# A change to a kernel

A Trainium2 kernel in raw Bass. Each change is traced through the code before it is run; then its result is given, and at the end why.

## The inputs

The reference program's inputs, by name, type and shape:

~~~text
x: float32 [2, 2048, 512]
ctx_1024: float32 [2, 77, 512]
mask_BxS2_ff1: float32 [2, 77]
g_xattn: float32 [2]
g_ffn: float32 [2]
L0_xattn_Wq: float32 [512, 512]
L0_xattn_bq: float32 [512]
L0_xattn_Wk: float32 [512, 512]
L0_xattn_bk: float32 [512]
L0_xattn_Wv: float32 [512, 512]
L0_xattn_bv: float32 [512]
L0_xattn_Wo: float32 [512, 512]
L0_xattn_bo: float32 [512]
L0_ffn_rhs: float32 [512, 512]
L1_xattn_Wq: float32 [1024, 512]
L1_xattn_Wk: float32 [1024, 512]
L1_xattn_Wv: float32 [1024, 512]
L1_xattn_Wo: float32 [512, 1024]
L1_xattn_bo: float32 [512]
L1_ffn_prototypes: float32 [32, 512]
L1_ffn_B: float32 [32, 16, 512]
L1_ffn_A: float32 [32, 512, 16]
L1_ffn_bias: float32 [32, 512]
L1_ffn_temp: float32 []
~~~

## The kernel

This version passes the check below. Parts that the changes do not touch are left out, as marked.

~~~python
from contextlib import ExitStack
import concourse.bass as bass
from concourse import mybir
P = 128
D = 512
FT = D // P
B, T = 2, 2048
TILES = B * T // P
PER_B = T // P
HEADS = 16
KEYS = 77
HK = HEADS * KEYS
# ... lines 13 to 15 left out
PROTOS, RANK = 32, 16
# ... lines 17 to 24 left out
QSC = 2.0 ** -19
OSC = 2.0 ** -14
HS = 2.0 ** 6
WTS = 2.0 ** 5
SLOTS = 6
# ... lines 30 to 32 left out
AX = mybir.AxisListType.X
# ... lines 34 to 38 left out
def build(nc, x, ctx_in, mask, g_xattn, g_ffn, Wq0, bq0, Wk0, bk0, Wv0, bv0, Wo0, bo0, rhs,
          Wq1, Wk1, Wv1, Wo1, bo1, protos, Bw, Aw, biasw, temp, out):
    with ExitStack() as ctx:
        def sb(name, shape, dt=F32):
            return ctx.enter_context(nc.sbuf_tensor(name, shape, dt))
        def sem(name):
            return ctx.enter_context(nc.semaphore(name))
        PS = ctx.enter_context(nc.psum_tensor("PS", [P, 8, 512], F32))
# ... lines 47 to 89 left out
        rests = [None, arena(HK), None]
# ... lines 91 to 101 left out
        rests[2] = arena(D)
# ... lines 103 to 111 left out
        WT = f32kf[:, 2048:2048 + 2 * D].rearrange("p (u f n) -> p u f n", u=2, f=FT)
# ... lines 113 to 129 left out
        rests[0] = f32kf[:, FT * D + kw + vw:FT * D + kw + vw + HK]
# ... lines 131 to 143 left out
        praw = f32kf[:, 7424:7424 + D]
        ident = sb("ident", [P, P])
        sel16 = sb("sel16", [P, P], BF16)
        ones32 = sb("ones32", [P, P])
        e80 = sb("e80", [P, P])
        iota32 = sb("iota32", [P, PROTOS])
        gates = sb("gates", [P, 4])
        tinv = sb("tinv", [P, 1])
        magic = sb("magic", [P, 2])
        half = sb("half", [P, 2])
        mone = sb("mone", [P, 1])
        bias_q = sb("bias_q", [P, 3, 4])
        mk = sb("mk", [P, B, KEYS])
        amx = sb("amx", [P, 6, 8])
        amr = sb("amr", [P, 6, 8])
        amxe = sb("amxe", [P, 4])
        amre = sb("amre", [P, 4])
        sc = sb("sc", [P, 16])
        st = sb("st", [P, 2, 2, 6])
        mv = sb("mv", [P, 2, 2, 2])
        rstd = sb("rstd", [P, 2, 2, 3])
        mx = sb("mx", [P, 2, HEADS])
        smx = sb("smx", [P, 2, 3, HEADS])
        lsb = sb("lsb", [P, 2, 4])
        rt = sb("rt", [P, 2, PROTOS])
        m8 = sb("m8", [P, 8])
        i8 = sb("i8", [P, 8], U32)
        rw = sb("rw", [P, 16])
        x2 = sb("x2", [P, 2])
        oh = sb("oh", [P, 2, PROTOS])
        wt = sb("wt", [P, PROTOS])
        tg = sb("tg", [P, 8])
        def scores_bank(k):
            return PS[:, S_BANK + k, 0:BANK_HEADS[k] * KEYS]
        def by_head(ap):
            return ap.rearrange("p (h k) -> p h k", k=KEYS)
        def scores_parts():
            two = PS[:, S_BANK:S_BANK + 2, 0:6 * KEYS].rearrange("p b (h k) -> p b h k", k=KEYS)
            return [(two, slice(0, 12 * KEYS), slice(0, 12), (2, 6)),
                    (by_head(PS[:, S_BANK + 2, 0:4 * KEYS]), slice(12 * KEYS, HK), slice(12, 16), (4,))]
        def cut(ap, shape):
            return ap.rearrange("p (a b) -> p a b", a=shape[0]) if len(shape) == 2 else ap
        KBlk = [KB.rearrange("p (j b k) -> p j b k", j=tiles_of(l), b=B) for l in range(2)]
        VBlk = VB.rearrange("p (j c) -> p j c", j=8)
        VTl = VT.rearrange("p (j b k) -> p j b k", j=8, b=B)
        s_const = sem("consts_made")
        s_constv = sem("scalar_inputs_used")
        s_x = [sem(f"x_loaded_in_{name}_steps") for name in ("even", "odd")]
        s_hi = sem("weights0_hi")
        s_v_turned = sem("values0_turned")
        s_v_hi = sem("values0_hi")
        s_v_lo = sem("values0_lo")
        s_small = sem("small_inputs_loaded")
        s_ctx = sem("context_loaded")
        s_slot = [sem(f"chunk_slot{i}_loaded") for i in range(SLOTS)]
        s_wq = sem("wq_loaded")
        s_early = sem("experts_loaded")
        s_praw = sem("prototypes_loaded")
        s_bo = sem("bo_loaded")
        s_zero = sem("setup_zeroed")
        s_pad = sem("probs_padded")
        s_cT_ps = sem("context_turned")
        s_cT = sem("context_turned_copied")
        s_turn = sem("chunk_turned")
        s_turned = sem("chunk_turned_copied")
        s_kv_ps = sem("kv_projected")
        s_kv = sem("kv_copied")
        s_am = sem("absmax_per_partition")
        s_amr = sem("absmax_over_partitions")
        s_ame = sem("expert_absmax_per_partition")
        s_amre = sem("expert_absmax_over_partitions")
        s_sc = sem("scales_step")
        s_scale = sem("scales_ready")
        s_escale = sem("expert_scales_ready")
        s_kf_ps = sem("folded_keys_product")
        s_kfh = sem("folded_keys_hi")
        s_kfl = sem("folded_keys_lo")
        s_vb = sem("value_window_filled")
        s_vw_ps = sem("folded_values_product")
        s_vwh = sem("folded_values_hi")
# ... lines 224 to 229 stand in the diff
        s_rq = sem("rhs_step")
        s_pr_ps = sem("prototypes_turned")
        s_pr = sem("prototypes_step")
        s_p2_ps = sem("prototype_norms")
        s_dw = sem("expert_weights_hi")
        s_dwl = sem("expert_weights_lo")
        s_gate = sem("gates_ready")
        L = {}
        for name in ("stats", "mean_var", "var_eps", "rstd", "ln", "ln_hi", "ln_lo", "x_T", "scores", "max",
                     "shifted", "exp", "sum", "inv_sum", "probs", "probs_hi", "probs_lo", "p_T_hi", "p_T_lo", "attn_out",
                     "x_attn", "f_stats", "f_mean_var", "f_var_eps", "f_rstd", "f_ln", "absmax", "lhs_scale",
                     "lhs_inv", "quant", "quant_int", "q_T", "ffn0_out", "ffn0_scaled", "x_ffn0",
                     "q", "q_hi", "q_lo", "pv", "pv_hi", "pv_lo", "scaled_inv", "ln_bias", "f_ln_bias", "quant_scaled", "quant_round", "ffn0_col",
                     "sq_sum", "d_hi", "d_lo", "d_T", "hidden", "dots", "dist_a", "dist_b", "best", "best_at",
                     "route", "gap", "gap_exp", "weighted", "h_hi", "w_hi", "h_lo", "w_lo", "h_T", "ffn1_out",
                     "x_ffn1", "stored"):
            L[name] = sem(name)
        def chunk_list(layer):
            n = tiles_of(layer)
            by_rows = ((Wk0, Wv0, Wq0), (Wk1, Wv1))[layer]
            wo = (Wo0, Wo1)[layer]
            src = [w[P * j:P * j + P, :] for w in by_rows for j in range(n)]
            src += [wo[:, P * j:P * j + P].rearrange("(q p) c -> p q c", p=P) for j in range(n)]
            return src
        chunks0 = 4 * tiles_of(0)
        n_exp = 2 * FT
        first_kv = 2 * tiles_of(0)
        first_link = 9
        units = B * FT
        x_first = 4
        VALUE_BANKS = 5
        LN_AT = B * ROWT - 5
        def values_bank(v):
            return 8 - VALUE_BANKS + v % VALUE_BANKS
        x_rows = x.rearrange("b (t p) d -> p (b t) d", p=P)
        def setup0():
            J, hpt = tiles_of(0), per_tile(0)
            dhd = P // hpt
            chunks = chunk_list(0)
            n_kv = 2 * J
            with nc.Block() as block:
                @block.sync
                def _(sp):
                    sp.dma_start(craw[0:KEYS], ctx_in.rearrange("b k d -> k b d")).then_inc(s_ctx, 16)
                    for c, src in enumerate(chunks):
                        if c >= SLOTS:
                            sp.wait_ge(s_turn, c - SLOTS + 1)
                        dst = ring[:, c % SLOTS, :]
                        if c >= n_kv + J:
                            dst = dst.rearrange("p (q c) -> p q c", q=FT)
                        sp.dma_start(dst, src).then_inc(s_slot[c % SLOTS], 16)
                        if c in (n_kv + J - 1, len(chunks) - 1):
                            k = c // (len(chunks) - 1)
                            tiles = slice(x_first * k, x_first * k + x_first)
                            sp.dma_start(X[:, tiles, :], x_rows[:, tiles, :]).then_inc(s_x[k], 16)
                    sp.dma_start(rraw, rhs.rearrange("(f p) o -> p f o", p=P)).then_inc(s_rhs, 16)
                    sp.wait_ge(L["ln_lo"], 1)
                    sp.dma_start_transpose(xT.rearrange("p w f t -> p (w f) t"),
                                           xs.rearrange("p w d -> p (w d)")).then_inc(L["x_T"], 16)
                @block.gpsimd
                def _(pool):
                    pool.memset(ident[:], 0.0).then_inc(s_const, 1)
                    pool.memset(e80[:], 0.0).then_inc(s_const, 1)
                    pool.memset(sel16[:], 0.0).then_inc(s_const, 1)
                    pool.wait_ge(s_const, 3)
                    pool.affine_select(out=ident[:], in_=ident[:], compare_op=ALU.not_equal, fill=1.0, base=0,
                                       pattern=[[-1, P]], channel_multiplier=1)
                    pool.affine_select(out=e80[:], in_=e80[:], compare_op=ALU.not_equal, fill=1.0,
                                       base=-(HK % P), pattern=[[1, P]], channel_multiplier=P).then_inc(s_const, 1)
                    pool.memset(amx[:], 0.0)
                    pool.memset(amxe[:], 0.0)
                    pool.memset(KB, 0.0).then_inc(s_zero, 1)
                    pool.memset(V0, 0.0).then_inc(s_zero, 1)
                    pool.memset(ones32[:], 1.0)
                    pool.memset(magic[:, 0:1], MAGIC)
                    pool.memset(magic[:, 1:2], -MAGIC)
                    pool.memset(half[:, 0:1], -0.5)
                    pool.memset(half[:, 1:2], 0.5)
                    pool.memset(mone[:], -1.0)
                    pool.iota(iota32[:], [[1, PROTOS]], base=0, channel_multiplier=0,
                              allow_small_or_imprecise_dtypes=True).then_inc(s_zero, 1)
                    pool.wait_ge(s_zero, 3)
                    pool.wait_ge(L["mean_var"], 1)
                    pool.tensor_scalar(rstd[:, 0, 0, 0:1], mv[:, 0, 0, 1:2], EPS, None, ALU.add).then_inc(L["var_eps"], 1)
                    pool.wait_ge(L["var_eps"], 1)
                    pool.tensor_tensor(rstd[:, 0, 0, 1:2], rstd[:, 0, 0, 0:1], half[:, 0:1],
                                       ALU.pow).then_inc(L["rstd"], 1)
                    pool.wait_ge(L["rstd"], 1)
                    pool.tensor_scalar(rstd[:, 0, 0, 2:3], mv[:, 0, 0, 0:1], rstd[:, 0, 0, 1:2], -1.0, ALU.mult,
                                       ALU.mult).then_inc(L["ln_bias"], 1)
                    pool.wait_ge(L["ln_bias"], 1)
                    pool.wait_ge(s_am, 1)
                    pool.partition_all_reduce(amr[:].rearrange("p a b -> p (a b)"), amx[:].rearrange("p a b -> p (a b)"),
                                              P, RMAX).then_inc(s_amr, 1)
                    pool.wait_ge(s_amr, 1)
                    for n in range(2):
                        for item in range(3):
                            row_rest(pool, item, n)
                @block.scalar
                def _(act):
                    act.dma_start(tg[:, 0:2], g_xattn.partition_broadcast(P)).then_inc(s_small, 16)
                    act.dma_start(tg[:, 2:4], g_ffn.partition_broadcast(P)).then_inc(s_small, 16)
                    act.dma_start(tg[:, 4:5], temp.partition_broadcast(P)).then_inc(s_small, 16)
                    act.dma_start(mk[32:33], mask.rearrange("(a b) k -> a b k", a=1)).then_inc(s_small, 16)
                    for k, vec in enumerate((bq0, bk0, bv0)):
                        act.dma_start(bias_q[:, k, :], vec.rearrange("(j p) -> p j", p=P),
                                      allow_slow_non_contiguous=True).then_inc(s_small, 16)
                    act.dma_start(BO, bo0.partition_broadcast(P)).then_inc(s_bo, 16)
                    act.wait_ge(s_small, 16 * 7)
                    act.activation(gates[:], tg[:, 0:4], ACT.Tanh).then_inc(s_gate, 1)
                    act.wait_ge(s_cT_ps, 1)
                    act.copy(cT, PS[:, 0:2, 0:2 * B * KEYS].rearrange("p a (f k) -> p a f k", f=2)).then_inc(s_cT, 1)
                    for c in range(len(chunks)):
                        act.wait_ge(s_turn, c + 1)
                        src = PS[:, G6 + c % 2, :]
                        if 2 <= c < n_kv:
                            act.wait_ge(s_kv_ps, c - 1)
                        if c < n_kv:
                            dst = WT[:, c % 2].rearrange("p f n -> p (f n)")
                        else:
                            dst = WQT0[:, c - n_kv] if c < n_kv + J else WOT0[:, c - n_kv - J]
                        act.copy(dst, src).then_inc(s_turned, 1)
                    act.wait_ge(L["ln_bias"], 1)
                    act.activation(xn, X[:, 0, :], ACT.Identity, bias=rstd[:, 0, 0, 2:3],
                                   scale=rstd[:, 0, 0, 1:2]).then_inc(L["ln"], 1)
                    act.wait_ge(L["ln"], 1)
                    act.activation(xs[:, 0], xn, ACT.Copy, scale=XS).then_inc(L["ln_hi"], 1)
                    act.wait_ge(s_scale, 1)
                    for n, (halves16, raw, k) in enumerate(weights0):
                        act.activation(halves16[:, 0], raw, ACT.Copy, scale=sc[:, k:k + 1]).then_inc(s_hi, 1)
                        if n == 1:
                            for item in range(3):
                                row_piece(act, item, 0)
                    for n, group in enumerate(groups_v):
                        act.wait_ge(s_v_turned, n + 1)
# ... lines 365 to 372 stand in the diff
                def _(pe):
                    def turn(c):
                        pe.wait_ge(s_slot[c % SLOTS], 16 * (c // SLOTS + 1))
                        if c >= 2:
                            pe.wait_ge(s_turned, c - 1)
                        for q in range(FT):
                            mm = pe.transpose(PS[:, G6 + c % 2, P * q:P * q + P], ring[:, c % SLOTS, P * q:P * q + P],
                                              ident[:])
                        mm.then_inc(s_turn, 1)
                    def project(c):
                        pe.wait_ge(s_turned, c + 1)
                        if c >= 2:
                            pe.wait_ge(s_kv, c - 1)
                        for f in range(FT):
                            mm = pe.matmul(PS[:, 4 + c % 2, 0:B * KEYS], WT[:, c % 2, f, :], cT[:, f, :],
                                           start=(f == 0), stop=(f == FT - 1))
                        mm.then_inc(s_kv_ps, 1)
                    pe.wait_ge(s_const, 4)
                    pe.wait_ge(s_ctx, 16)
                    for b in range(B):
                        for f in range(FT):
                            mm = pe.transpose(PS[:, f // 2, B * KEYS * (f % 2) + KEYS * b:B * KEYS * (f % 2) + KEYS * b + KEYS],
                                              craw[0:KEYS, b, P * f:P * f + P], ident[0:KEYS, 0:KEYS])
                    mm.then_inc(s_cT_ps, 1)
                    turn(0)
                    pe.wait_ge(s_cT, 1)
                    for c in range(len(chunks)):
                        if c + 1 < len(chunks):
                            turn(c + 1)
                        if c < n_kv:
                            project(c)
                    pe.wait_ge(s_kv, n_kv)
                    for b in range(B):
                        for p in range(HEADS // 2):
                            j, r = divmod(2 * p, hpt)
                            mm = pe.matmul(PS[:, 3 * b + p // 3, 2 * KEYS * (p % 3):2 * KEYS * (p % 3) + 2 * KEYS],
                                           bias_q[:, 0, j:j + 1].to_broadcast([P, P]),
                                           KBlk[0][:, j, b, KEYS * r:KEYS * r + 2 * KEYS], start=True, stop=True)
                        mm.then_inc(s_row_ps, 1)
                    pe.wait_ge(s_turned, len(chunks))
                    for n, group in enumerate(groups_v):
                        if n >= 2:
                            pe.wait_ge(s_v_lo, n - 1)
                        for m, (b, j, i) in enumerate(group):
                            c = 512 * (FT * b + j) + P * (i - first_row_tile(0, j))
                            mm = pe.transpose(PS[:, G6 + n % 2, P * m:P * m + P], V0[:, c:c + P], ident[:])
                        mm.then_inc(s_v_turned, 1)
                @block.vector
                def _(dve):
                    done = [0]
                    def link(ins):
                        done[0] += 1
                        ins.then_inc(s_sc, 1)
                        dve.wait_ge(s_sc, done[0])
                    def largest(kind, j, src):
                        return dve.tensor_reduce(amx[:, kind, j:j + 1], src, AX, ALU.max, apply_absolute_value=True)
                    def lo_half(n):
                        halves16, raw, k = weights0[n]
                        dve.wait_ge(s_hi, n + 1)
                        dve.scalar_tensor_tensor(halves16[:, 1], raw, sc[:, k:k + 1], halves16[:, 0], ALU.mult,
                                                 ALU.subtract)
                    dve.wait_ge(s_const, 4)
                    for q in range(0, P, 32):
                        dve.memset(sel16[q:q + 1, :], 1.0)
                    dve.wait_ge(s_zero, 2)
                    dve.wait_ge(s_small, 16 * 7)
                    dve.tensor_reduce(amx[:, 5, 0:2], bias_q[:, 1:3, :], AX, ALU.max, apply_absolute_value=True)
                    for c in range(n_kv):
                        dve.wait_ge(s_kv_ps, c + 1)
                        j = c % J
                        src = PS[:, 4 + c % 2, 0:B * KEYS]
                        largest(1 + c // J, j, src)
                        src = src.rearrange("p (b k) -> p b k", b=B)
                        off = 0 if c < J else hpt * KEYS * j - P * first_row_tile(0, j)
                        block_of = KBlk[0] if c < J else V0.rearrange("p (b j c) -> p j b c", b=B, j=J)
                        for r in range(hpt):
                            rows = slice(dhd * r, dhd * r + dhd)
                            ins = dve.tensor_scalar(block_of[rows, j, :, off + KEYS * r:off + KEYS * r + KEYS], src[rows],
                                                    bias_q[rows, 1 + c // J, j:j + 1], None, ALU.add)
                        ins.then_inc(s_kv, 1)
                    dve.wait_ge(s_x[0], 16)
                    dve.bn_stats(st[:, 0, 0, :], X[:, 0, :]).then_inc(L["stats"], 1)
                    dve.wait_ge(L["stats"], 1)
                    dve.bn_aggr(mv[:, 0, 0, :], st[:, 0, 0, :]).then_inc(L["mean_var"], 1)
                    for c in range(2 * J):
                        dve.wait_ge(s_turned, n_kv + c + 1)
                        ins = largest(0, c, WQT0[:, c]) if c < J else largest(3, c - J, WOT0[:, c - J])
                    ins.then_inc(s_am, 1)
                    dve.wait_ge(s_amr, 1)
                    link(dve.tensor_reduce(sc[:, 4:8], amr[:, 0:4], AX, ALU.max))
                    link(dve.tensor_tensor(sc[:, 5:7], sc[:, 5:7], amr[:, 5, 0:2], ALU.add))
                    link(dve.tensor_scalar(sc[:, 4:8], sc[:, 4:8], TINY, None, ALU.max))
                    link(dve.reciprocal(sc[:, 8:12], sc[:, 4:8]))
                    link(dve.tensor_scalar(sc[:, 8:12], sc[:, 8:12], WS, None, ALU.mult))
                    dve.scalar_tensor_tensor(sc[:, 2:3], sc[:, 4:5], float(dhd) ** -0.5 / (XS * QSC * WS * WS), sc[:, 5:6],
                                             ALU.mult, ALU.mult)
                    dve.scalar_tensor_tensor(sc[:, 12:13], sc[:, 8:9], XS * QSC, sc[:, 9:10], ALU.mult, ALU.mult)
                    dve.wait_ge(s_gate, 1)
                    link(dve.scalar_tensor_tensor(sc[:, 3:4], sc[:, 6:7], 1.0 / (PSC * OSC * WS * WS), sc[:, 7:8],
                                                  ALU.mult, ALU.mult))
                    dve.tensor_scalar(sc[:, 3:4], sc[:, 3:4], gates[:, 0:1], None, ALU.mult)
                    dve.scalar_tensor_tensor(sc[:, 13:14], sc[:, 10:11], PSC * OSC, sc[:, 11:12], ALU.mult,
# ... lines 475 to 490 stand in the diff
                    dve.reciprocal(tinv[:], tg[:, 5:6])
        def row_terms(item, rows):
            if item == 2:
                return [(BO[rows], slice(0, D), False)]
            return [(PS[rows, 3 * item:3 * item + 2, 0:6 * KEYS], slice(0, 12 * KEYS), True),
                    (PS[rows, 3 * item + 2, 0:4 * KEYS], slice(12 * KEYS, HK), False)]
        def row_of(item):
            return row[:, item, :] if item < 2 else rowbo
        def halves(ap, two):
            return ap.rearrange("p (a k) -> p a k", a=2) if two else ap
        def row_piece(act, item, n):
            dst = row_of(item)
            rows = slice((0, 64, 96)[n], P)
            if n == 0:
                if item < 2:
                    act.wait_ge(s_row_ps, item + 1)
                else:
# ... lines 508 to 525 stand in the diff
            dst = row_of(item)
            dve.wait_ge(s_row[item], 1)
            if item == 2:
                dve.memset(dst[32:33], 0.0)
            else:
                dve.tensor_scalar(by_head(dst[32:33]), mk[32:33, item:item + 1, :].to_broadcast([1, HEADS, KEYS]),
                                  1.0, NEG, ALU.not_equal, ALU.mult)
        def rhs_absmax(dve):
            dve.wait_ge(s_rhs, 16)
            dve.tensor_reduce(rabs, rraw.rearrange("p f o -> p o f"), AX, ALU.max,
                              apply_absolute_value=True).then_inc(s_rmax, 1)
        def rhs_scales(dve):
            dve.wait_ge(s_rmaxr, 1)
            dve.tensor_scalar(cg, cg, TINY, 1.0 / INT8_MAX, ALU.max, ALU.mult).then_inc(s_rq, 1)
            dve.wait_ge(s_rq, 1)
            dve.reciprocal(rabs, cg).then_inc(s_rq, 1)
            dve.wait_ge(s_rq, 2)
            dve.tensor_scalar(cg, cg, gates[:, 2:3], None, ALU.mult)
            dve.tensor_tensor(rraw, rraw, rabs.unsqueeze(1).to_broadcast([P, FT, D]), ALU.mult).then_inc(s_rq, 1)
        def quantise_rhs(dve):
            dve.wait_ge(s_rq, 3)
            dve.tensor_scalar(rraw, rraw, MAGIC, MAGIC + INT8_MAX, ALU.add, ALU.min).then_inc(s_rq, 1)
            dve.wait_ge(s_rq, 4)
            dve.tensor_scalar(rq, rraw, MAGIC - INT8_MAX, -MAGIC, ALU.max, ALU.add).then_inc(s_rq, 1)
        def setup1():
            J, hpt = tiles_of(1), per_tile(1)
            dhd = P // hpt
            chunks = chunk_list(1)
            n_kv = 2 * J
            l0 = chunks0
            e0 = chunks0
            a0 = e0 + n_exp
            turned_all = a0 + len(chunks)
            kv0 = first_kv
            n0 = TILES
            scaling = float(dhd) ** -0.5
            with nc.Block() as block:
                @block.sync
                def _(sp):
                    sp.dma_start(craw[0:KEYS], ctx_in.rearrange("b k d -> k b d")).then_inc(s_ctx, 16)
                    for c, src in enumerate(chunks):
                        if c >= SLOTS:
                            sp.wait_ge(s_turn, a0 + c - SLOTS + 1)
                        dst = ring[:, (l0 + c) % SLOTS, :]
                        if c >= n_kv:
                            dst = dst.rearrange("p (q c) -> p q c", q=FT)
                        sp.dma_start(dst, src).then_inc(s_slot[(l0 + c) % SLOTS], 16)
                    sp.wait_ge(L["ln_lo"], n0 + 1)
                    sp.dma_start_transpose(xT.rearrange("p w f t -> p (w f) t"),
                                           xs.rearrange("p w d -> p (w d)")).then_inc(L["x_T"], 16)
                @block.gpsimd
                def _(pool):
                    pool.memset(BO, 0.0)
                    pool.memset(KB, 0.0).then_inc(s_zero, 1)
                    pool.memset(VB, 0.0).then_inc(s_zero, 1)
                    pool.wait_ge(s_zero, 5)
                    def fill_window(b, j):
                        off = hpt * KEYS * j - P * first_row_tile(1, j)
                        for r in range(hpt):
                            rows = slice(dhd * r, dhd * r + dhd)
                            last = pool.tensor_copy(VBlk[rows, j, off + KEYS * r:off + KEYS * r + KEYS],
                                                    VTl[rows, j, b, :])
                        last.then_inc(s_vb, 1)
                    for j in range(J):
                        if j == 0:
                            pool.wait_ge(s_ame, 1)
                            pool.partition_all_reduce(amre[:], amxe[:], P, RMAX).then_inc(s_amre, 1)
                            pool.wait_ge(s_amre, 1)
                        pool.wait_ge(s_kv, kv0 + J + j + 1)
                        fill_window(0, j)
                    pool.wait_ge(s_vb, J)
                    for n, kinds in enumerate((slice(0, 2), slice(2, 5))):
                        pool.wait_ge(s_am, n + 2)
                        pool.partition_all_reduce(amr[:, kinds].rearrange("p a b -> p (a b)"),
                                                  amx[:, kinds].rearrange("p a b -> p (a b)"),
                                                  P, RMAX).then_inc(s_amr, 1)
                        pool.wait_ge(s_amr, n + 2)
                    for j in range(J):
                        pool.wait_ge(s_vw_ps, last_row_tile(1, j) + 1)
                        fill_window(1, j)
# ... lines 606 to 615 left out
                def _(act):
                    act.dma_start(praw[0:PROTOS, :], protos).then_inc(s_praw, 16)
                    for c in range(n_exp):
                        act.wait_ge(s_turn, e0 + c + 1)
                        dst = (btf if c < FT else adf)[:, :, P * (c % FT):P * (c % FT) + P]
                        act.copy(dst, PS[:, G6 + c % 2, :].rearrange("p (f n) -> p f n", f=FT)).then_inc(s_turned, 1)
# ... lines 622 to 627 left out
                    act.dma_start(BO[0:1, :], bo1.rearrange("(a d) -> a d", a=1)).then_inc(s_bo, 16)
                    for c in range(len(chunks)):
                        act.wait_ge(s_turn, a0 + c + 1)
                        src = PS[:, G6 + c % 2, :]
                        if c < n_kv:
                            if c >= 2:
                                act.wait_ge(s_kv_ps, kv0 + c - 1)
                            act.copy(WT[:, c % 2].rearrange("p f n -> p (f n)"), src).then_inc(s_turned, 1)
                        else:
                            act.copy(WOT[:, c - n_kv, :], src).then_inc(s_turned, 1)
                        if 10 <= c < 13:
                            if c == 10:
                                act.wait_ge(s_escale, 1)
                            dst, raw, k = ((bt, btf, 8), (ad, adf, 9), (pw, ptf, 10))[c - 10]
                            act.activation(dst[:, 0], raw, ACT.Copy, scale=sc[:, k:k + 1]).then_inc(s_dw, 1)
                        if c == 13:
                            rows = slice(0, 3 * PROTOS)
                            act.activation(bs[rows], bsf[rows], ACT.Copy, scale=sc[rows, 14:15]).then_inc(s_dw, 1)
                    act.wait_ge(s_scale, 2)
                    act.wait_ge(s_dwl, 1)
                    for u in range(units):
# ... lines 649 to 651 left out
                        act.activation(Kf[:, b, 0, f, 0:12 * KEYS].rearrange("p (a k) -> p a k", a=2),
                                       PS[:, k0:k0 + 2, 0:6 * KEYS], ACT.Copy, scale=sc[:, 0:1]).then_inc(s_kfh, 1)
                        act.activation(Kf[:, b, 0, f, 12 * KEYS:HK], PS[:, k0 + 2, 0:4 * KEYS], ACT.Copy,
                                       scale=sc[:, 0:1]).then_inc(s_kfh, 1)
                    act.wait_ge(s_scale, 3)
                    for v in range(B * ROWT):
                        b, i = divmod(v, ROWT)
                        act.wait_ge(s_vw_ps, v + 1)
                        act.activation(Vw[:, b, 0, i, :], PS[:, values_bank(v), :], ACT.Copy,
                                       scale=sc[:, 1:2]).then_inc(s_vwh, 1)
                        if v == LN_AT + 2:
                            act.wait_ge(L["ln_bias"], n0 + 1)
                            act.activation(xn, X[:, 0, :], ACT.Identity, bias=rstd[:, 0, 0, 2:3],
                                           scale=rstd[:, 0, 0, 1:2]).then_inc(L["ln"], 1)
                            act.wait_ge(L["ln"], n0 + 1)
                            act.activation(xs[:, 0], xn, ACT.Copy, scale=XS).then_inc(L["ln_hi"], 1)
                @block.tensor
                def _(pe):
                    def turn(c, src):
                        if a0 + c >= 2:
                            pe.wait_ge(s_turned, a0 + c - 1)
                        for q in range(FT):
                            mm = pe.transpose(PS[:, G6 + c % 2, P * q:P * q + P], src[:, P * q:P * q + P], ident[:])
# ... lines 675 to 727 left out
                    def score_row(b):
# ... lines 729 to 735 left out
                        mm.then_inc(s_row_ps, 1)
                    pe.wait_ge(s_bo, 32)
# ... lines 738 to 753 left out
                def _(dve):
                    done = [first_link]
                    def link(ins):
                        done[0] += 1
                        ins.then_inc(s_sc, 1)
                        dve.wait_ge(s_sc, done[0])
                    def largest(kind, j, src):
                        return dve.tensor_reduce(amx[:, kind, j:j + 1], src, AX, ALU.max, apply_absolute_value=True)
                    dve.wait_ge(s_zero, 4)
                    prototypes(dve)
                    for c in range(n_kv):
                        dve.wait_ge(s_kv_ps, kv0 + c + 1)
                        j = c % J
                        src = PS[:, 4 + c % 2, 0:B * KEYS].rearrange("p (b k) -> p b k", b=B)
                        if c >= J:
                            dst = VTl[:, j]
                            ins = dve.tensor_copy(dst, src)
                        else:
                            for r in range(hpt):
                                rows = slice(dhd * r, dhd * r + dhd)
                                dst = KBlk[1][rows, j, :, KEYS * r:KEYS * r + KEYS]
                                ins = dve.tensor_copy(dst, src[rows])
                        ins.then_inc(s_kv, 1)
# ... lines 777 to 779 left out
                        else:
# ... lines 781 to 783 left out
                            ins = largest(0, j, wqn[:, j, :])
                            if j == J - 1:
                                ins.then_inc(s_am, 1)
# ... lines 787 to 794 left out
                    dve.tensor_scalar(sc[:, 2:3], sc[:, 2:3], scaling / (WS * XS), None, ALU.mult).then_inc(s_scale, 1)
                    for u in range(units):
# ... lines 797 to 810 left out
                        if u == 3:
                            dve.wait_ge(s_bo, 32)
                            dve.tensor_reduce(amx[:, 4, 0:1], BO, AX, ALU.max, apply_absolute_value=True).then_inc(s_am, 1)
                        if u == 5:
# ... lines 815 to 822 left out
                            dve.tensor_scalar(sc[:, 3:4], sc[:, 3:4], 1.0 / (WS * PSC), gates[:, 1:2],
                                              ALU.mult, ALU.mult).then_inc(s_scale, 1)
# ... lines 825 to 842 left out
        def expert_weights(dve, link, c):
            if c in (2, 3, 4, 5):
# ... lines 845 to 849 left out
                ins = dve.tensor_reduce(amxe[0:raw.shape[0], c - 2:c - 1], raw, AX, ALU.max,
                                        apply_absolute_value=True)
                if c == 5:
                    ins.then_inc(s_ame, 1)
# ... lines 854 to 864 left out
            if 12 <= c < 15:
                dst, src, k = ((bt, btf, 8), (ad, adf, 9), (pw, ptf, 10))[c - 12]
                dve.wait_ge(s_dw, c - 11)
                ins = dve.scalar_tensor_tensor(dst[:, 1].rearrange("p f n -> p (f n)"), src.rearrange("p f n -> p (f n)"),
                                               sc[:, k:k + 1], dst[:, 0].rearrange("p f n -> p (f n)"), ALU.mult,
                                               ALU.subtract)
            if c == 15:
                lo = slice(PROTOS, 2 * PROTOS)
# ... lines 873 to 876 left out
        def loop(layer):
# ... lines 878 to 924 left out
            with nc.Block() as block:
                @block.gpsimd
                def _(pool):
# ... lines 928 to 953 left out
                    def route(at):
                        n = [0]
                        def link(ins):
                            n[0] += 1
                            ins.then_inc(L["route"], 1)
# ... lines 959 to 1004 left out
                def _(act):
                    def layernorm(at, k, stage, dst, used):
# ... lines 1007 to 1009 left out
                        act.activation(dst, X[:, at.n, :], ACT.Identity, bias=rstd[:, k, at.u, 2:3],
                                       scale=rstd[:, k, at.u, 1:2]).then_inc(L[stage + "ln"], 1)
                    def ln_hi(at):
                        after(act, "ln", at)
                        after(act, "x_T", at, back=1, per=16)
                        act.activation(xs[:, 0], xn, ACT.Copy, scale=XS).then_inc(L["ln_hi"], 1)
# ... lines 1016 to 1019 left out
                    def exponentials(at):
                        after(act, "shifted", at)
                        act.activation(PROB[at.u], PROB[at.u], ACT.Exp, scale=sc[:, 2:3]).then_inc(L["exp"], 1)
                    def quant_scaled(at):
                        after(act, "lhs_inv", at)
                        after(act, "quant_int", at, back=1)
                        act.activation(xq, xf, ACT.Copy, scale=lsb[:, at.u, 2:3]).then_inc(L["quant_scaled"], 1)
# ... lines 1027 to 1032 left out
                    def q_hi(at):
                        after(act, "scores", at, back=1)
                        after(act, "q", at)
                        act.activation(qT16[:, 0].rearrange("p j t -> p (j t)"), QT, ACT.Copy,
                                       scale=QSC).then_inc(L["q_hi"], 1)
                    def pv_hi(at):
                        after(act, "attn_out", at, back=1)
                        after(act, "pv", at)
                        act.activation(oT16[:, 0].rearrange("p j t -> p (j t)"), OT, ACT.Copy,
                                       scale=OSC).then_inc(L["pv_hi"], 1)
                    def scale_ffn0(at):
                        after(act, "x_ffn0", at, back=1)
                        after(act, "ffn0_out", at)
                        act.activation(dq, FFN0, ACT.Copy, scale=lsb[:, at.u, 1:2]).then_inc(L["ffn0_scaled"], 1)
                    def gap_exp(at):
                        after(act, "gap", at)
                        act.activation(rw[:, 7:8], rw[:, 6:7], ACT.Exp, scale=tinv[:, 0:1]).then_inc(L["gap_exp"], 1)
                    def h_hi(at):
# ... lines 1051 to 1053 left out
                        act.activation(hs[:, 2 * D:2 * D + 2 * PROTOS].rearrange("p (c n) -> p c n", c=2),
                                       wt[:].unsqueeze(1).to_broadcast([P, 2, PROTOS]), ACT.Copy,
                                       scale=WTS).then_inc(L["w_hi"], 1)
                    def d_hi(at):
                        after(act, "f_ln", at)
                        after(act, "d_T", at, back=1, per=16)
                        act.activation(ds[:, 0], xf, ACT.Copy, scale=XS).then_inc(L["d_hi"], 1)
# ... lines 1061 to 1233 left out
                def _(dve):
                    def statistics(at, k, stage, src):
                        if src:
                            after(dve, src, at, alone=True)
# ... lines 1238 to 1254 left out
                    def shift_scores(at):
                        after(dve, "scores", at)
                        for src, cols, heads, shape in scores_parts():
                            ins = dve.tensor_reduce(cut(mx[:, at.u, heads], shape), src, AX, ALU.max)
                        ins.then_inc(L["max"], 1)
                        after(dve, "max", at)
                        after(dve, "probs_lo", at, back=PROB_BUFS)
                        for src, cols, heads, shape in scores_parts():
                            o = PROB[at.u][:, cols]
# ... lines 1264 to 1266 left out
                            ins = dve.tensor_tensor(o, src, m, ALU.subtract)
                        ins.then_inc(L["shifted"], 1)
# ... lines 1269 to 1299 left out
                    def h_lo(at):
# ... lines 1301 to 1303 left out
                        hi, lo = (slice(2 * D + k * PROTOS, 2 * D + (k + 1) * PROTOS) for k in (1, 2))
# ... lines 1305 to 1378 left out
                def _(sp):
                    def turn(out, halves, name):
                        sp.dma_start_transpose(out, halves).then_inc(L[name], 16)
# ... lines 1382 to 1459 left out
~~~

## The check

Each version is built for the chip and then run in the instruction-level simulator with its race detector on. The run must end, and the outputs must be finite and agree with the reference within bounds. A version can fail by a data race, a semaphore race, a deadlock, NaN or inf, wrong values, a read of memory that it has not written, or a refusal by the build. The simulator fills memory that was never written with NaN and refuses most reads of bytes that still belong to an earlier tile.

## Change 1, to the kernel above

~~~diff
--- before.py
+++ after.py
@@ -224,6 +224,7 @@
         s_vwl = sem("folded_values_lo")
         s_row_ps = sem("score_row_product")
         s_row = [sem(f"row{i}_step") for i in range(3)]
+        s_row_whole = sem("whole_rows")
         s_rhs = sem("rhs_loaded")
         s_rmax = sem("rhs_absmax")
         s_rmaxr = sem("rhs_absmax_over_partitions")
@@ -365,8 +366,8 @@
                         act.activation(V16[:, 0, 4 * n:4 * n + len(group), :].rearrange("p n d -> p (n d)"),
                                        PS[:, G6 + n % 2, 0:P * len(group)], ACT.Copy,
                                        scale=sc[:, 10:11]).then_inc(s_v_hi, 1)
-                    for item in range(3):
-                        row_piece(act, item, 1)
+                        if 2 <= n < 5:
+                            row_piece(act, n - 2, 1)
                     for item in range(3):
                         row_piece(act, item, 2)
                 @block.tensor
@@ -475,16 +476,18 @@
                                              ALU.mult).then_inc(s_scale, 1)
                     dve.wait_ge(L["ln_hi"], 1)
                     dve.scalar_tensor_tensor(xs[:, 1], xn, XS, xs[:, 0], ALU.mult, ALU.subtract).then_inc(L["ln_lo"], 1)
+                    for item in range(3):
+                        row_whole(dve, item)
                     lo_half(0)
                     lo_half(1)
+                    for item in range(3):
+                        row_mask(dve, item)
                     lo_half(2)
                     for n, group in enumerate(groups_v):
                         dve.wait_ge(s_v_hi, n + 1)
                         lo, hi = (V16[:, w, 4 * n:4 * n + len(group), :].rearrange("p n d -> p (n d)") for w in (1, 0))
                         dve.scalar_tensor_tensor(lo, PS[:, G6 + n % 2, 0:P * len(group)], sc[:, 10:11], hi, ALU.mult,
                                                  ALU.subtract).then_inc(s_v_lo, 1)
-                    for item in range(3):
-                        row_mask(dve, item)
                     link(dve.tensor_scalar(tg[:, 5:6], tg[:, 4:5], -1.0, None, ALU.mult))
                     link(dve.tensor_tensor(tg[:, 5:6], tg[:, 5:6], tg[:, 4:5], ALU.max))
                     link(dve.tensor_scalar(tg[:, 5:6], tg[:, 5:6], 0.1, None, ALU.max))
@@ -508,18 +511,25 @@
                     act.wait_ge(s_bo, 16)
                 k = 12 + item // 2
                 for src, cols, two in row_terms(item, rows):
-                    act.activation(halves(dst[:, cols], two), src, ACT.Copy, scale=sc[:, k:k + 1])
-                rows = slice(64, P)
-                for src, cols, two in row_terms(item, rows):
-                    ins = act.activation(halves(rests[item][rows, cols], two), src, ACT.Copy, scale=sc[rows, k:k + 1])
+                    ins = act.activation(halves(dst[:, cols], two), src, ACT.Copy, scale=sc[:, k:k + 1])
             else:
                 act.wait_ge(s_row[item], 2 * n)
                 ins = act.copy(dst[rows], rests[item][rows])
             ins.then_inc(s_row[item], 1)
+        def row_whole(dve, item):
+            rows, k = slice(64, P), 12 + item // 2
+            if item < 2:
+                dve.wait_ge(s_row_ps, item + 1)
+            else:
+                dve.wait_ge(s_bo, 16)
+            for src, cols, two in row_terms(item, rows):
+                ins = dve.tensor_scalar(halves(rests[item][rows, cols], two), src, sc[rows, k:k + 1], None, ALU.mult)
+            ins.then_inc(s_row_whole, 1)
         def row_rest(pool, item, n):
             dst, rest = row_of(item), rests[item]
             rows = slice((64, 96)[n], P)
             pool.wait_ge(s_row[item], 2 * n + 1)
+            pool.wait_ge(s_row_whole, item + 1)
             pool.tensor_tensor(rest[rows], rest[rows], dst[rows], ALU.subtract).then_inc(s_row[item], 1)
             pool.wait_ge(s_row[item], 2 * n + 2)
         def row_mask(dve, item):
~~~

### Trace

1. The hunks, in order.
 - A semaphore `s_row_whole` is created.
 - Act: `row_piece(act, n - 2, 1)` moves into the `groups_v` loop at n = 2, 3, 4. The pieces with n = 2 stay after it.
 - DVE: three `row_whole` calls are added after the `ln_lo` write, and the `row_mask` calls move from after the values loop to between `lo_half(1)` and `lo_half(2)`.
 - `row_piece` with n = 0 no longer writes `rests[item]`. The increment now hangs on the last `dst` write.
 - New `row_whole` on DVE reads `PS` banks 0-2 or 3-5 (or `BO`) and `sc[rows, k:k+1]`, writes `rests[item]` on partitions 64-127, and increments `s_row_whole`.
 - `row_rest` gains a wait on `s_row_whole`.

2. Counts of `s_row[item]`. Act piece 0 gives 1, pool rest 0 gives 2. Act piece 1 waits for 2 and gives 3, pool rest 1 waits for 3 and gives 4, and act piece 2 waits for 4 and gives 5. `s_row_whole` reaches 1, 2, 3 in item order, from DVE alone. The pool waits `item + 1`: 1, 2, 3 in its first round, already met in its second. No wait can be met by a stranger's increment.

3. Is there a cycle? Act does hi 0, hi 1, the three first pieces, then hi 2. DVE does the three wholes, which need `s_row_ps` 1, 2 and `s_bo` 16, then `lo_half(0)` and `lo_half(1)` on `s_hi` 1, 2, then `row_mask` on `s_row[item] >= 1`. Act's first pieces need nothing from `lo_half`. `lo_half(2)` then needs `s_hi` 3, which act issues freely. At group 2 act needs `s_row[0] >= 2`; the pool gives it after piece 0 and whole 0. At group 4 act needs `s_row[2] >= 2`, which the pool gives after whole 2. Between items 0 and 2 of its first round the pool needs no n = 1 piece. No cycle.

4. Are there at least five groups? The windows of 308 columns start at 0, 308, 616 and 924. They touch row tiles 0-2, 2-4, 4-7 and 7-9, that is 3 + 3 + 4 + 3 = 13 per batch and 26 for two. The indexing `4 * n` puts four in a group, which makes seven groups. The definition of `groups_v` is left out, but n = 4 exists under that indexing.

5. The moved `row_mask` writes partition 32 only. Piece 0 wrote partitions 0-127 and is covered by the wait for 1. Pieces 1 and 2 write from 64 and 96, and the pool reads from 64. Nothing later touches partition 32 in this block. `mk` was loaded under `s_small` 112, waited for at the top of DVE. This move closes.

6. `rests[item]`: the writer is now DVE, and its first reader, the pool, waits for `s_row_whole`. The later act copies are chained through `s_row`. The earlier writer waited for the same `s_row_ps` or `s_bo`. `lo_half(1)` could read its raw weights while those old writes ran, so the `rests` ranges were already separate from them. The arena layout is left out, so its other tenants cannot be tested further.

7. Operands of `row_whole`: a VectorE read of PSUM with one tensor input, start partition 64, and a `[64, 1]` pointer scalar from `sc[64:128]`. The output shapes match: 2 by 462 columns, then 308. Legal.

8. Who writes `sc[:, 12:13]` before `row_whole(0)`? DVE's own `scalar_tensor_tensor`, followed by a `link` instruction whose completion DVE waits for. The queue is in order, so column 12 is covered.

9. Who writes `sc[:, 13:14]` before `row_whole(2)`, where k = 12 + 2 // 2 = 13? The DVE instruction that ends in `.then_inc(s_scale, 1)`. Does DVE wait for it? Its next wait is `L["ln_hi"]`, which act raises before its own `act.wait_ge(s_scale, 1)`. Then come `s_row_ps` from the PE, which does not depend on scales, and `s_bo` from a DMA. None follows from `s_scale`. Earlier, `lo_half` was the first reader after this point, and its `s_hi` wait did carry `s_scale` through act; `row_whole` stands before it. The Trainium skill's VectorE page says a same-engine read after write needs a semaphore, with the measured stale read removed by one intervening op. Here five ops intervene, so the value would probably be right, but no wait orders the pair. The printed code waits in such chains each time (`link`, `stats`, `s_rq`).

10. PSUM banks. Act's `row_piece(item, 0)` reads banks 3·item to 3·item+2 on partitions 0-127. DVE's `row_whole(item)` reads the same banks on 64-127. Does anything order them? Both wait for `s_row_ps >= item + 1`. Act additionally needs `s_scale` and its own hi 0 and hi 1. DVE needs `ln_hi`, earlier in act's queue. `row_whole` signals only the pool, and act's first pieces wait for no pool or DVE step after `s_scale`. So they are unordered in quadrants 64-95 and 96-127 of banks 0-5. The skill's PSUM page counts ScalarE read against VectorE read on one bank and quadrant as a collision, reads included. Previously act did both reads in its own queue. In the values loop, by contrast, `s_v_hi` and `s_v_lo` keep the two engines apart on each bank.

11. Weighing. Counts, progress, partitions and shapes hold. Two unordered pairs remain: the missing wait between the write of `sc[:, 13:14]` and `row_whole(2)`, present on every schedule, and the shared PSUM banks of act and DVE, which depend on how the detector treats two reads. Both belong to the same class. The forecast is a race report in the first setup block, with a pass remaining possible if the detector accepts in-order DVE reads and read-read sharing.

Verdict before the run: it fails with a data race (chance of passing: 24 in 100).

### Result

The version failed with a data race.

~~~text
RaceCondition: Single-core race (core 0)
READ(sc) without proper synchronization with prior op WRITE(sc) which is DVE instruction #65, but this READ is only synchronized with DVE instructions through #63.
Prior Instruction I-533 : DVE TensorScalarPtr out=[dt.float32@sc_set+13:[[16, 128], [1, 1]]] in=[dt.float32@sc_set+10:[[16, 128], [1, 1]], 2, dt.float32@sc_set+11:[[16, 128], [1, 1]]] op0=AluOpType.mult reverse0=False op1=AluOpType.mult reverse1=False apply_transpose=False is_tensor_scalar_addr=False is_scalar_tensor_tensor=True is_tensor_tensor_scan=False negate_second_output=False  update:S[scales_ready]++1
Current Instruction I-543 : DVE TensorScalarPtr wait:S[bo_loaded]>=16 out=[dt.float32@ARENA_set+997792:[[15360, 64], [1, 512]]] in=[dt.float32@ARENA_set+997280:[[15360, 64], [1, 512]], dt.float32@sc_set+1037:[[16, 64], [1, 1]]] op0=AluOpType.mult reverse0=False op1=AluOpType.bypass reverse1=False apply_transpose=False is_tensor_scalar_addr=False is_scalar_tensor_tensor=False is_tensor_tensor_scan=False negate_second_output=False  update:S[whole_rows]++1
~~~

## Trying a fix

Step 9 found it: I-533, DVE #65, writes `sc[:, 13:14]`; I-543, `row_whole(2)`, reads it ordered only through #63. DVE needs `s_scale` at 1. Step 10's ACT and DVE reads of one PSUM bank need `s_row[item]` at 1 as well.

~~~diff
--- before.py
+++ after.py
@@ -477,4 +477,5 @@
                     dve.wait_ge(L["ln_hi"], 1)
                     dve.scalar_tensor_tensor(xs[:, 1], xn, XS, xs[:, 0], ALU.mult, ALU.subtract).then_inc(L["ln_lo"], 1)
+                    dve.wait_ge(s_scale, 1)
                     for item in range(3):
                         row_whole(dve, item)
@@ -520,4 +521,5 @@
             rows, k = slice(64, P), 12 + item // 2
             if item < 2:
+                dve.wait_ge(s_row[item], 1)
                 dve.wait_ge(s_row_ps, item + 1)
             else:
~~~

The `s_scale` wait orders both scale columns before all three calls. The `s_row[item]` wait puts each DVE bank read after ACT's read. ACT's first pieces need no `row_whole` or `lo_half`, so no cycle forms, and the pool's next increment of `s_row[item]` stays behind `s_row_whole`. The remaining risk is an arena tenant in a left-out line or a fault in the moved pieces or masks that the first report hid. Chance of passing: 85 in 100.

The patched version passed the check.

The run confirms that the patched version passes; it was not run on a chip. The patch cures the reported fault. The bank wait also carries `s_scale` through act's pieces, so from item 0 on it would order the scale reads too, and no run tested either hunk alone. It gives up the overlap of the two engines' reads of one item's banks. Item 2 reads `BO`, outside PSUM, and needs no such wait.

## Why change 1 failed

The deciding rule is the checker's, shown by the message: queue order alone does not cover a DVE read after a DVE write. The Trainium skill's VectorE page agrees, but says one intervening DVE op removed the stale read, so with five here this pair alone would likely read correctly on a chip.

Before the change act read this scale after its own `s_scale` wait, and DVE's first `lo_half` came after `s_hi`, which carries it.

The bank wait meets another rule: by the skill's PSUM page, two engines that read one bank and quadrant together collide on a chip. Act's queue alone used to make both reads. No message names this pair.

The trace in hindsight. The forecast was right, and step 9 decided it. Its five intervening ops recount as one `ln_lo` write plus two terms each for items 0 and 1. The result settles step 11's doubt whether the checker accepts in-order DVE reads: it does not. Whether the checker would report step 10's PSUM overlap stays untested: the first run stopped at the `sc` pair, and the patched version orders the banks. Step 4 inferred the group count from indexing, with `groups_v` left out, and step 6 rested on an arena layout that is left out.

To carry over. When work moves from ScalarE to VectorE, check each operand that VectorE itself wrote for a wait that covers that write, since the old reader's semaphore wait stays behind. Check also whether both engines now access the same PSUM bank and quadrant, reads included, with nothing that orders them.
